# A change to a kernel

A Trainium2 kernel in raw Bass. Each change is traced through the code before it is run; then its result is given, and at the end why.

## The inputs

From the reference program:

~~~python
kernel_name = 'mk_gnn_preln_d1_gnn_r8_6d69e6'
~~~

The reference program's inputs, by name, type and shape:

~~~text
x: float32 [6250, 64]
src: int32 [200000]
dst: int32 [200000]
edge_attr_8: float32 [200000, 8]
L0_gnn_pp_W1: float32 [64, 64]
L0_gnn_pp_b1: float32 [64]
L0_gnn_pp_W2: float32 [64, 64]
L0_gnn_pp_b2: float32 [64]
L0_gnn_pi_W1: float32 [128, 64]
L0_gnn_pi_b1: float32 [64]
L0_gnn_pi_W2: float32 [64, 64]
L0_gnn_pi_b2: float32 [64]
L0_gnn_pi_W3: float32 [64, 512]
L0_gnn_ii_W1: float32 [64, 64]
L0_gnn_ii_b1: float32 [64]
L0_gnn_ii_W2: float32 [64, 64]
L0_gnn_ii_b2: float32 [64]
~~~

## The kernel

This version passes the check below. Parts that the changes do not touch are left out, as marked.

~~~python
from contextlib import ExitStack
import numpy as np
import concourse.bass as bass
from concourse import mybir
def program(nc, x, src, dst, edge_attr, pp_W1, pp_b1, pp_W2, pp_b2, pi_W1, pi_b1, pi_W2, pi_b2, pi_W3,
            ii_W1, ii_b1, ii_W2, ii_b2, out, u_tab, v_tab, loc_tab):
    f32, i32, u32, bf16 = mybir.dt.float32, mybir.dt.int32, mybir.dt.uint32, mybir.dt.bfloat16
    ALU, ACT, AX = mybir.AluOpType, mybir.ActivationFunctionType, mybir.AxisListType
    N, D = x.shape
    E, NB = edge_attr.shape
    P = 128
    EPS = 1e-5
    NPP = 50
    NP = N // NPP
    PAIRS = NPP // 2
    CHUNKS = [(q, min(4, PAIRS - q)) for q in range(0, PAIRS, 4)]
    NC = len(CHUNKS)
    HALF = 24
    X_CUTS = [0, 12, 24, 38, 50]
    ON_ACT = (2, 5, 6)
    TILES = 4
    GE = P * TILES
    FULL = E // GE
    PART = (E - FULL * GE) // TILES
    NG = FULL + 1
    RB = 4
    RQ = -(-NG // RB)
    W = P // 3
    BW = 512
    NBLK = -(-N // BW)
    F = NB * D
    FC = F // P
    NBT = TILES * NB
    QT = P // TILES
    UR = 8
    VR = 4
    HR = 4
    BR = 8
    BT = 4
    PIECE = 16
    PIECES = -(-FULL // PIECE)
    LD = 8
    UN = UR
    LOOP_END = NG // UN * UN
    VPR = 4
# ... lines 46 to 48 left out
    with ctx:
        def sb(name, shape, dt=f32):
            return ctx.enter_context(nc.sbuf_tensor(name, shape, dt))
        def sem(name):
            return ctx.enter_context(nc.semaphore(name))
        def sems(name, n):
            return [sem(f"{name}{i}") for i in range(n)]
        x_sb = sb("x_sb", [NP, NPP * D])
# ... lines 57 to 62 left out
        acc = acc_all[0:D + 1, :]
# ... lines 64 to 71 left out
        w_out = sb("w_out", [D + 1, D])
        z_bias = sb("z_bias", [P, 1])
# ... lines 74 to 97 left out
        iw1 = sb("iw1", [D, D])
        wraw = sb("wraw", [D, 3, D])
        w3 = sb("w3", [D, D * NB])
        wt = sb("wt", [D, 3, D])
        a12 = sb("a12", [D, 2, D])
        w3t = sb("w3t", [D, F])
        b2col = sb("b2col", [D, 1])
        pb1col = sb("pb1col", [D, 1])
        b2row = sb("b2row", [1, D])
        uvw = sb("uvw", [P, 2, P])
        stats = sb("stats", [NP, 7, NPP])
        rowst = sb("rowst", [RQ, 5, RB])
        span1 = sb("span1", [1, 1])
        ones1 = sb("ones1", [1, P])
        dst_raw = sb("dst_raw", [RQ, RB, GE], i32)
        loc_rows = sb("loc_rows", [RQ, RB, TILES, P], bf16)
        a_t = acc_all[:, 0:PAIRS * NP]
        v_parts = acc_all[0:NP, PAIRS * NP:PAIRS * NP + VPR * 12 * D].bitcast(bf16).rearrange(
            "p (r i w d) -> p r i w d", r=VPR, w=3, d=D)
        h_t = st_sb[:, :, 0:4 * NP]
        u_out = basis[0:NP, 8 * PIECE * NBT:8 * PIECE * NBT + NPP * D].rearrange("p (i d) -> p i d", d=D)
        v_rest = loc_bc[0:NP].rearrange("p r e -> p (r e)").bitcast(f32).rearrange("p (r i d) -> p r i d", r=2, d=D)
        node_area = o_sb[0:NP, :, :, :].rearrange("p a c e -> p (a c e)")
        xn = node_area[:, 0:NPP * D].rearrange("p (i d) -> p i d", d=D)
        bn = node_area[:, NPP * D:NPP * (D + 6)].rearrange("p (i s) -> p i s", s=6)
        spread_ps = ctx.enter_context(nc.psum_tensor("spread_ps", [P, TILES, FC * P], f32))
        bank = [spread_ps[:, i, :] for i in range(TILES)] + [
            ctx.enter_context(nc.psum_tensor(f"bank{i}", [P, 512], f32))[:, :] for i in range(TILES, 8)]
# ... lines 126 to 129 left out
        x_in = sems("x_in", len(X_CUTS) - 1)
        w1_in = sem("w1_in")
        w2_in = sem("w2_in")
        weights_in = sem("weights_in")
        padded = sem("padded")
        consts = sem("consts")
        rows_in = sem("rows_in")
        first = sem("first")
        var_made = sem("var_made")
        sq_done = sem("sq_done")
        scales = sem("scales")
        normed_v = sem("normed_v")
        normed_a = sem("normed_a")
        wprep_pe = sem("wprep_pe")
        wprep_act = sem("wprep_act")
        made = sem("made")
# ... lines 146 to 151 left out
        u_stored = sem("u_stored")
# ... lines 153 to 156 left out
        v_ready = sem("v_ready")
        v_stored = sems("v_stored", VPR)
# ... lines 159 to 165 left out
        acc_zero = sem("acc_zero")
# ... lines 167 to 207 left out
        y_ready = sem("y_ready")
        stored = sem("stored")
        block = ctx.enter_context(nc.Block())
        def nodes_of(c):
            q0, n = CHUNKS[c]
            return slice(2 * q0, 2 * (q0 + n)), 2 * n
        def ld_count(k):
            return 32 * (k // LD + 1)
        V_STORES = [16 * len(range(i, NC, VPR)) for i in range(VPR)]
        N_WEIGHTS = 8
        STEPS = range(NG + 5)
        def has(g):
            return 0 <= g < NG
        @block.sync
        def _(sp):
            xv = x.rearrange("(p i) d -> p (i d)", i=NPP)
            for k, (lo, hi) in enumerate(zip(X_CUTS, X_CUTS[1:])):
                sp.dma_start(x_sb[:, lo * D:hi * D], xv[:, lo * D:hi * D]).then_inc(x_in[k], 16)
            edges = edge_attr[0:FULL * GE, :].rearrange("(g p j) b -> p g (j b)", p=P, j=TILES)
            bv = basis[:, :].rearrange("p (g f) -> p g f", f=NBT)
            ids = lambda of: of[0:FULL * GE].rearrange("(g p j) -> p g j", p=P, j=TILES)
            src_to = src_e[:, :].rearrange("p (g j) -> p g j", j=TILES)
            dst_to = dst_e.rearrange("p (g j) -> p g j", j=TILES)
            rest = lambda of: of[FULL * GE:E].rearrange("(p j) -> p j", j=TILES)
            def cut_of(k):
                return slice(k * PIECE, min((k + 1) * PIECE, FULL))
            def load_src(k):
                sp.dma_start(src_to[:, cut_of(k), :], ids(src)[:, cut_of(k), :]).then_inc(ld[k % LD], 16)
            def load_basis(k):
                sp.dma_start(bv[:, cut_of(k), :], edges[:, cut_of(k), :]).then_inc(ld[k % LD], 16)
            def load_last():
                sp.dma_start(src_e[0:PART, FULL * TILES:], rest(src)).then_inc(last_in, 16)
                sp.dma_start(basis[0:PART, FULL * NBT:], edge_attr[FULL * GE:E, :].rearrange(
                    "(p j) b -> p (j b)", j=TILES)).then_inc(last_in, 16)
# ... lines 242 to 244 left out
                "(b q e) -> q b e", b=RB - 1, e=GE)).then_inc(rows_in, 16)
            sp.dma_start(dst_raw[0:FULL - whole, RB - 1, :], dst[whole * GE:FULL * GE].rearrange(
                "(q e) -> q e", e=GE)).then_inc(rows_in, 16)
            sp.dma_start(dst_raw[FULL - whole:FULL - whole + 1, RB - 1, 0:E - FULL * GE],
                         dst[FULL * GE:E].rearrange("(q e) -> q e", q=1)).then_inc(rows_in, 16)
            load_src(0)
            u_v = u_tab.rearrange("(p i) d -> p i d", i=NPP)
            v_v = v_tab.rearrange("(p i) w d -> p i (w d)", i=NPP)
            for c in range(NC):
                i, n = nodes_of(c)
                sp.wait_ge(u_ready, c + 1)
                sp.dma_start(u_v[:, i, :], u_out[:, i, :]).then_inc(u_stored, 16)
            sp.wait_ge(loc_made, 1)
            sp.dma_start(loc_tab.rearrange("(b q) e -> q b e", b=RB),
                         loc_rows[:, :, :, :].rearrange("q b j p -> q b (j p)")).then_inc(loc_stored, 16)
            load_basis(0)
            for c in range(NC):
                i, n = nodes_of(c)
                sp.wait_ge(v_ready, c + 1)
                sp.dma_start(v_v[:, i, :], v_parts[:, c % VPR, 0:n, :, :].rearrange("p i w d -> p i (w d)")
                             ).then_inc(v_stored[c % VPR], 16)
            sp.wait_ge(base_read, 1)
            sp.wait_ge(flag_ready, 1)
            is_fast = sp.value_load(fast[0:1, 0:1], min_val=0, max_val=1)
            for i in range(VPR):
                sp.wait_ge(v_stored[i], V_STORES[i])
            sp.wait_ge(loc_stored, 16)
            sp.wait_ge(u_stored, 16 * NC)
            with sp.If(is_fast):
                for n in range(NG):
                    if has(n):
                        g = n
                        k = g // PIECE + (2 if g >= PIECE else 1 + (g == 4))
                        if g % PIECE == 2 * (g < PIECE) + 2 * (g == 4) and k < PIECES:
                            if k >= LD:
                                sp.wait_ge(part1, k - LD + 1)
                            load_src(k)
                            load_basis(k)
                        if g == (PIECES - 2) * PIECE:
                            load_last()
                        start = sp.value_load(base_row[0:1, g:g + 1], min_val=0, max_val=N - W)
# ... lines 286 to 291 left out
                        sp.dma_start(v_win[:, g % VR, :], v_tab[bass.ds(start, W), :, :].rearrange("n w d -> w n d")
                                     ).then_inc(v_in[g % VR], 16)
            with sp.Else():
                for k in range(PIECES):
                    if k >= LD:
                        sp.wait_ge(ld[k % LD], ld_count(k - LD))
                    if k >= 1:
                        load_src(k)
                        load_basis(k)
                    sp.dma_start(dst_to[:, cut_of(k), :], ids(dst)[:, cut_of(k), :]).then_inc(cols_in, 16)
                load_last()
                sp.dma_start(dst_e[0:PART, FULL * TILES:], rest(dst)).then_inc(cols_in, 16)
            ov = out.rearrange("(p i) d -> p (i d)", i=NPP)
            cuts = [0, 3, 6, 7]
            for lo, hi in zip(cuts, cuts[1:]):
                cols = slice(lo * 8 * D, min(hi * 8, NPP) * D)
                sp.wait_ge(y_ready, hi)
                sp.dma_start(ov[:, cols], x_sb[:, cols]).then_inc(stored, 16)
            sp.wait_ge(stored, 48)
        @block.gpsimd
        def _(pool):
            nc.gpsimd.memset(w1[:], 0.0)
            nc.gpsimd.memset(dst_raw[:, RB - 1, :], N)
            pool.drain().then_inc(padded, 1)
            nc.gpsimd.memset(ident[:], 0.0)
            pool.drain()
            nc.gpsimd.affine_select(out=ident[:], in_=ident[:], compare_op=ALU.not_equal, fill=1.0, base=0,
                                    pattern=[[-1, P]], channel_multiplier=1)
            nc.gpsimd.memset(ones1[:], 1.0)
            nc.gpsimd.memset(uvw[:], 0.0)
            nc.gpsimd.iota(iota_i[:, 0:1], pattern=[[0, 1]], base=0, channel_multiplier=1)
            pool.drain().then_inc(consts, 1)
            nc.gpsimd.iota(iota_f[:], pattern=[[1, BW]], base=0, channel_multiplier=0,
                           allow_small_or_imprecise_dtypes=True)
            nc.gpsimd.memset(b_parts[:], 0.0)
            nc.gpsimd.memset(t_sb[:], 1.0)
            nc.gpsimd.memset(basis[:, FULL * NBT:], 0.0)
            nc.gpsimd.memset(src_e[:, FULL * TILES:], 0)
            nc.gpsimd.memset(dst_e[:, FULL * TILES:], N)
            pool.drain().then_inc(consts, 1)
            pool.wait_ge(flag_ready, 1)
            is_fast = pool.value_load(fast[0:1, 0:1], min_val=0, max_val=1)
            pool.wait_ge(u_stored, 16 * NC)
            with pool.If(is_fast):
                for g in range(NG):
                    k = g // PIECE
                    if g == FULL:
                        pool.wait_ge(last_in, 32)
                    if g % PIECE == 0:
                        pool.wait_ge(ld[k % LD], ld_count(k))
                    if g >= UR:
                        pool.wait_ge(s_ready, g - UR + 1)
                    for j in range(TILES):
                        pool.indirect_dma_start(
                            out=u_rows[:, g % UR, j, :], out_offset=None, in_=u_tab[:, :],
                            in_offset=bass.IndirectOffsetOnAxis(
                                ap=src_e[:, g * TILES + j:g * TILES + j + 1].bitcast(u32), axis=0),
                        ).then_inc(u_in[g % UR], 16)
            with pool.Else():
                for i in range(VPR):
                    pool.wait_ge(v_stored[i], V_STORES[i])
                v_lines = v_tab.rearrange("n w d -> n (w d)")
                with pool.Fori(0, NG) as g:
                    pool.wait_ge(g_idx, g + 1)
                    pool.sem_inc(held, 1)
                    for j in range(TILES):
                        pool.indirect_dma_start(
                            out=u_rows[:, 0, j, :], out_offset=None, in_=u_tab[:, :],
                            in_offset=bass.IndirectOffsetOnAxis(ap=idx_u[:, j:j + 1].bitcast(u32), axis=0),
                        ).then_inc(g_rows, 16)
                        pool.indirect_dma_start(
                            out=v_rows[:, j, :, :].rearrange("p w d -> p (w d)"), out_offset=None, in_=v_lines,
                            in_offset=bass.IndirectOffsetOnAxis(ap=idx_v[:, j:j + 1].bitcast(u32), axis=0),
                        ).then_inc(g_rows, 16)
        @block.scalar
        def _(act):
            col = lambda v: v.rearrange("(p a) -> p a", a=1)
            row = lambda v: v.rearrange("(a d) -> a d", a=1)
            twice = lambda v: v.rearrange("(a p c) -> a p c", a=1, c=1).to_broadcast([2, D, 1])
            for dest, source in [
                (wraw[:, 0, :], pp_W2), (wraw[:, 1:3, :], pi_W1.rearrange("(h k) d -> k h d", h=2)),
                (p2[:], pi_W2),
            ]:
                act.dma_start(dest, source).then_inc(w2_in, 16)
            act.wait_ge(padded, 1)
            for dest, source in [(w1[0:D, 0:D], pp_W1), (w1[D:P, D:P], pp_W1), (b1col[:], twice(pp_b1))]:
                act.dma_start(dest, source).then_inc(w1_in, 16)
            for dest, source in [
                (b2col[:], col(pp_b2)), (pb1col[:], col(pi_b1)), (b2row[:], row(pi_b2)), (w3[:], pi_W3),
                (iw1[:], ii_W1), (w_out[0:D, :], ii_W2), (w_out[D:D + 1, :], row(ii_b2)), (z_bias[:], twice(ii_b1)),
            ]:
                act.dma_start(dest, source).then_inc(weights_in, 16)
            x3 = x_sb[:, :].rearrange("p (i d) -> p i d", d=D)
            def root(h):
                i = (slice(0, HALF), slice(HALF, NPP))[h]
                act.wait_ge(var_made, h + 1)
                nc.scalar.activation(stats[:, 4, i], stats[:, 3, i], ACT.Sqrt).then_inc(sq_done, 1)
            def norm(c, h):
                act.wait_ge(scales, h + 1)
                i, n = nodes_of(c)
                for k in range(i.start, i.stop):
                    last = nc.scalar.activation(xn[:, k, :], x3[:, k, :], ACT.Identity, bias=stats[:, 6, k:k + 1],
                                                scale=stats[:, 5, k:k + 1])
                last.then_inc(normed_a, 1)
            def relu(c):
                n = CHUNKS[c][1] * NP
                act.wait_ge(ht_ps_ready, c + 1)
                if c >= 2:
                    act.wait_ge(a_ps_ready, c - 1)
                nc.scalar.activation(h_t[:, c % 2, 0:n], bank[c % 2][:, 0:n], ACT.Relu).then_inc(ht_ready, 1)
            def tanh(c):
                q0, n = CHUNKS[c]
                act.wait_ge(a_ps_ready, c + 1)
                nc.scalar.activation(a_t[:, q0 * NP:(q0 + n) * NP], bank[2 + c % 2][:, 0:n * NP], ACT.Tanh,
                                     bias=b1col[:, 0:1]).then_inc(a_ready, 1)
            act.wait_ge(wprep_pe, 1)
            nc.scalar.copy(wt[:].rearrange("p a d -> p (a d)"), bank[6][0:D, 0:3 * D]).then_inc(wprep_act, 1)
            act.wait_ge(wprep_pe, 2)
            nc.scalar.copy(a12[:].rearrange("p a d -> p (a d)"), bank[6][0:D, 0:2 * D]).then_inc(wprep_act, 1)
            act.wait_ge(wprep_pe, 3)
            nc.scalar.copy(uvw[0:D, 0, :], bank[6][0:D, 128:128 + P])
            nc.scalar.copy(uvw[D:P, 1, :], bank[6][D:P, 128:128 + P]).then_inc(wprep_act, 1)
            root(0)
            norm(2, 0)
            relu(0)
            relu(1)
            root(1)
            act.wait_ge(w1_in, 48)
            tanh(0)
            relu(2)
            norm(5, 1)
            tanh(1)
            relu(3)
            norm(6, 1)
            tanh(2)
            for c in range(4, NC):
                relu(c)
                tanh(c - 1)
            tanh(NC - 1)
            act.wait_ge(wprep_pe, 4)
            nc.scalar.copy(s_bias[:], bank[6][:, 0:1])
            nc.scalar.copy(w3t[:], bank[7][0:D, :]).then_inc(wprep_act, 1)
            act.wait_ge(rows_done, 1)
            for b in range(RB):
                nc.scalar.activation(loc_rows[:, b, :, :].rearrange("q a (j e) -> q a j e", j=TILES),
                                     dst_raw[:, b, :].rearrange("q (a e j) -> q a j e", a=TILES, j=TILES),
                                     ACT.Identity, bias=rowst[:, 4, b:b + 1])
            act.drain().then_inc(loc_made, 1)
            act.wait_ge(wprep_pe, 5)
            nc.scalar.copy(g_sb[:].rearrange("p c d -> p (c d)"), bank[7][:, 0:FC * D]).then_inc(wprep_act, 1)
            def v_one(c):
                n = 2 * CHUNKS[c][1]
                act.wait_ge(v_ps_ready, c + 1)
                if c >= VPR:
                    act.wait_ge(v_stored[c % VPR], 16 * (c // VPR))
                nc.scalar.copy(v_parts[:, c % VPR, 0:n, 0, :],
                               bank[c % 4][0:NP, 0:n * D].rearrange("p (i d) -> p i d", d=D)).then_inc(v_first, 1)
            def v_two(c):
                n = 2 * CHUNKS[c][1]
                act.wait_ge(v_rested, c + 1)
                nc.scalar.copy(v_parts[:, c % VPR, 0:n, 1, :], v_rest[:, c % 2, 0:n, :]).then_inc(v_second, 1)
            for c in range(NC + 1):
                if c < NC:
                    v_one(c)
                if c >= 1:
                    v_two(c - 1)
            act.wait_ge(flag_ready, 1)
            is_fast = act.value_load(fast[0:1, 0:1], min_val=0, max_val=1)
            def tanh_z(r):
                return nc.scalar.activation(tt_sb[:, r, :], z_ps, ACT.Tanh, bias=z_bias[:, 0:1])
            def copy_t(r):
                return nc.scalar.copy(t_sb[:, r, :, 0:D].rearrange("p (h q) c -> p q h c", h=2),
                                      t_ps.rearrange("p (q h c) -> p q h c", q=2, h=2))
            def copy_st(r):
                tiles = st_sb[:, r, :].rearrange("p (a q j e) -> p j q a e", a=TILES, q=2, j=2)
                for j in range(2):
                    part = slice(j * D, (j + 1) * D)
                    for h in range(2):
                        last = nc.scalar.activation(tiles[h * D:(h + 1) * D, j], s_ps[r][part].rearrange(
                            "p (q a e) -> p q a e", q=2, a=TILES), ACT.Identity, bias=s_bias[part, 0:1])
                return last
# ... lines 473 to 489 left out
            with act.Else():
                with act.Fori(0, NG) as g:
                    act.wait_ge(g_ps, g + 1)
                    copy_st(0)
                    act.drain().then_inc(g_st, 1)
                    act.wait_ge(g_z, g + 1)
                    tanh_z(0).then_inc(g_tt, 1)
                    act.wait_ge(g_tps, g + 1)
                    copy_t(0).then_inc(g_t, 1)
        @block.vector
        def _(dve):
            x3 = x_sb[:, :].rearrange("p (i d) -> p i d", d=D)
            def bn_stats(k):
                dve.wait_ge(x_in[k], 16)
                for i in range(X_CUTS[k], X_CUTS[k + 1]):
                    last = nc.vector.bn_stats(bn[:, i, :], x3[:, i, :])
                return last
            def variance(h):
                i = (slice(0, HALF), slice(HALF, NPP))[h]
                dve.drain()
                nc.vector.tensor_tensor(stats[:, 0, i], bn[:, i, 1], bn[:, i, 4], ALU.add)
                nc.vector.tensor_tensor(stats[:, 1, i], bn[:, i, 1], bn[:, i, 4], ALU.subtract)
                nc.vector.tensor_tensor(stats[:, 2, i], bn[:, i, 2], bn[:, i, 5], ALU.add)
                dve.drain()
                nc.vector.scalar_tensor_tensor(out=stats[:, 1, i], in0=stats[:, 1, i], scalar=0.25,
                                               in1=stats[:, 1, i], op0=ALU.mult, op1=ALU.mult)
                nc.vector.tensor_scalar(stats[:, 2, i], stats[:, 2, i], 1.0 / D, EPS, ALU.mult, ALU.add)
                dve.drain()
                nc.vector.tensor_tensor(stats[:, 3, i], stats[:, 2, i], stats[:, 1, i], ALU.add).then_inc(var_made, 1)
                nc.vector.tensor_scalar(stats[:, 0, i], stats[:, 0, i], 0.5, None, ALU.mult)
            def scale(h):
                i = (slice(0, HALF), slice(HALF, NPP))[h]
                dve.wait_ge(sq_done, h + 1)
                nc.vector.reciprocal(stats[:, 5, i], stats[:, 4, i])
                dve.drain()
                nc.vector.scalar_tensor_tensor(out=stats[:, 6, i], in0=stats[:, 0, i], scalar=-1.0,
                                               in1=stats[:, 5, i], op0=ALU.mult, op1=ALU.mult).then_inc(scales, 1)
            def norm(c):
                i, n = nodes_of(c)
                wide = [NP, n, D]
                nc.vector.tensor_tensor(xn[:, i, :], x3[:, i, :], stats[:, 0, i].unsqueeze(2).to_broadcast(wide),
                                        ALU.subtract)
                dve.drain()
                nc.vector.tensor_tensor(xn[:, i, :], xn[:, i, :], stats[:, 5, i].unsqueeze(2).to_broadcast(wide),
                                        ALU.mult).then_inc(normed_v, 1)
            def u_copy(c):
                i, n = nodes_of(c)
                dve.wait_ge(u_ps_ready, c + 1)
                nc.vector.tensor_copy(u_out[:, i, :], bank[4 + c % 2][0:NP, 0:n * D].rearrange(
                    "p (i d) -> p i d", d=D)).then_inc(u_ready, 1)
            bn_stats(0)
            bn_stats(1)
            variance(0)
            dve.wait_ge(consts, 1)
            nc.vector.tensor_copy(ident_b[:], ident[:])
            nc.vector.tensor_copy(iota_p[:, 0:1], iota_i[:, 0:1])
            nc.vector.tensor_scalar(iota_i[:, 1:2], iota_i[:, 0:1], NB - 1, None, ALU.bitwise_and)
            scale(0)
            norm(0)
            norm(1)
            bn_stats(2)
            bn_stats(3)
            variance(1)
            for k in (1, 2):
                nc.vector.tensor_scalar(iota_p[:, k:k + 1], iota_p[:, 0:1], float(k * W), float(W), ALU.is_ge,
                                        ALU.mult)
            nc.vector.tensor_copy(iota_8[:], iota_i[:, 1:2])
            scale(1)
            norm(3)
            norm(4)
            nc.vector.tensor_tensor(iota_p[:, 1:2], iota_p[:, 1:2], iota_p[:, 2:3], ALU.add)
            dve.wait_ge(rows_in, 48)
            nc.vector.tensor_reduce(out=rowst[:, 0, :], in_=dst_raw[:], axis=AX.X, op=ALU.min)
            u_copy(0)
            dve.drain()
            nc.vector.tensor_scalar(rowst[:, 2, :], rowst[:, 0, :], float(N - W), None, ALU.min)
            u_copy(1)
            dve.drain()
# ... lines 568 to 579 left out
            u_copy(3)
            dve.wait_ge(consts, 2)
            nc.vector.tensor_scalar(spread[:], iota_f[:, 0:NB].unsqueeze(2).to_broadcast([P, NB, D]),
                                    iota_8[:, 0:1], None, ALU.is_equal).then_inc(made, 1)
            u_copy(4)
            u_copy(5)
# ... lines 586 to 588 left out
            dve.drain()
            nc.vector.tensor_scalar(fast[:], span1[:, 0:1], float(W), None, ALU.is_lt).then_inc(flag_ready, 1)
            nc.vector.tensor_copy(base_row[:], bank[4][0:1, 0:NG]).then_inc(base_read, 1)
            dve.wait_ge(flag_ready, 1)
            is_fast = dve.value_load(fast[0:1, 0:1], min_val=0, max_val=1)
            def v_less(c):
                n = 2 * CHUNKS[c][1]
                dve.wait_ge(v_first, c + 1)
                if c >= 2:
                    dve.wait_ge(v_ready, c - 1)
                nc.vector.tensor_tensor(v_rest[:, c % 2, 0:n, :], bank[c % 4][0:NP, 0:n * D].rearrange(
                    "p (i d) -> p i d", d=D), v_parts[:, c % VPR, 0:n, 0, :], ALU.subtract).then_inc(v_rested, 1)
            def v_three(c):
                n = 2 * CHUNKS[c][1]
                dve.wait_ge(v_second, c + 1)
                nc.vector.tensor_tensor(v_parts[:, c % VPR, 0:n, 2, :], v_rest[:, c % 2, 0:n, :],
                                        v_parts[:, c % VPR, 0:n, 1, :], ALU.subtract).then_inc(v_ready, 1)
            for c in range(NC + 1):
                if c < NC:
# ... lines 608 to 610 left out
            def products(r):
                return nc.vector.tensor_tensor(
                    o_sb[:, r, :, :].rearrange("p c (j e) -> p j c e", j=TILES),
                    st_sb[:, r, :].rearrange("p (j e) -> p j e", j=TILES).unsqueeze(2).to_broadcast(
                        [P, TILES, FC, P]),
                    spread_ps[:, :, :].rearrange("p j (c e) -> p j c e", c=FC), ALU.mult)
            def span_of(k):
                return min(PIECE, NG - k * PIECE)
            def parts_of(k):
                return b_parts[:, k % 2 * PIECE:k % 2 * PIECE + span_of(k), :, :]
            def rest_of(k):
                return b_rest[:, 0:span_of(k), :, :]
            def basis_of(k):
                return basis[:, k * PIECE * NBT:(k * PIECE + span_of(k)) * NBT].rearrange(
                    "p (g t b) -> p g t b", t=TILES, b=NB)
            def split_first(k):
                dve.wait_ge(ld[k % LD], ld_count(k))
                if k == PIECES - 1:
                    dve.wait_ge(last_in, 32)
                if k >= 2:
                    dve.wait_ge(turned, (k - 1) * (PIECE // BT))
                nc.vector.tensor_copy(parts_of(k)[:, :, :, 0:NB], basis_of(k)).then_inc(part1, 1)
            def split_less(k):
                dve.wait_ge(part1, k + 1)
                nc.vector.tensor_tensor(rest_of(k), basis_of(k), parts_of(k)[:, :, :, 0:NB], ALU.subtract
                                        ).then_inc(part1r, 1)
            def split_second(k):
                dve.wait_ge(part1r, k + 1)
                nc.vector.tensor_copy(parts_of(k)[:, :, :, NB:2 * NB], rest_of(k)).then_inc(part2, 1)
            def split_third(k):
                dve.wait_ge(part2, k + 1)
                nc.vector.tensor_tensor(parts_of(k)[:, :, :, 2 * NB:3 * NB], rest_of(k),
                                        parts_of(k)[:, :, :, NB:2 * NB], ALU.subtract).then_inc(part3, 1)
            def turn(m):
                g = m * BT
                dve.wait_ge(part3, g // PIECE + 1)
                if g >= BR:
                    dve.wait_ge(spread_ready, g - BR + BT)
                nc.vector.transpose(
                    bt_sb[:, g % BR:g % BR + BT, :].rearrange("p g e -> p (g e)"),
                    b_parts[:, g % (2 * PIECE):g % (2 * PIECE) + BT, :, :].rearrange("p g t q -> p (g t q)")
                ).then_inc(turned, 1)
            def places():
                dve.wait_ge(loc_ps, 1)
                for a in range(TILES):
                    last = nc.vector.tensor_copy(loc_e[:, :].rearrange("p (g a) -> p a g", a=TILES)[:, a],
                                                 bank[4 + a][:, 0:NG])
                last.then_inc(loc_ready, 1)
            def pick_t(g):
                dve.wait_ge(loc_in[g % VR], 16 * (g // VR + 1))
                if g >= 2:
                    dve.wait_ge(s_ready, g - 1)
                nc.vector.tensor_scalar(hot_t[:, g % 2, :], loc_bc[0:3 * W, g % VR, :], iota_p[0:3 * W, 0:1], None,
                                        ALU.is_equal).then_inc(hot_t_ready, 1)
            def zero_sums():
                dve.wait_ge(v_ready, NC)
                for i in range(VPR):
                    dve.wait_ge(v_stored[i], V_STORES[i])
                nc.vector.memset(acc, 0.0).then_inc(acc_zero, 1)
            with dve.If(is_fast):
                split_first(0)
                split_less(0)
                split_second(0)
                split_third(0)
                turn(0)
                places()
                pick_t(0)
                zero_sums()
                for n in STEPS:
                    if n == 4:
                        dve.wait_ge(acc_zero, 1)
                    if has(n - 4):
                        g = n - 4
                        start = dve.value_load(base_row[0:1, g:g + 1], min_val=0, max_val=N - W)
# ... lines 685 to 687 left out
                        dve.wait_ge(seg_ready, g + 1)
                        nc.vector.tensor_tensor(window, window, seg_ps, ALU.add).then_inc(acc_done, 1)
                    k = n // PIECE + 1
                    if k < PIECES:
# ... lines 692 to 721 left out
                dve.wait_ge(acc_done, NG)
            with dve.Else():
                for k in range(PIECES - LD, PIECES):
                    dve.wait_ge(ld[k % LD], ld_count(k))
                dve.wait_ge(last_in, 32)
                dve.wait_ge(cols_in, 16 * (PIECES + 1))
                zero_sums()
                dve.wait_ge(acc_zero, 1)
                dve.sem_inc(g_seg, 1)
                with dve.Fori(0, NG) as g:
                    nc.vector.tensor_copy(idx_u[:], src_e[:, bass.ds(g * TILES, TILES)])
                    nc.vector.tensor_copy(dcur[:], dst_e[:, bass.ds(g * TILES, TILES)])
                    for a in range(TILES):
# ... lines 735 to 741 left out
                    dve.drain()
                    nc.vector.tensor_scalar(idx_v[:], dcur[:], float(N - 1), None, ALU.min).then_inc(g_idx, 1)
                    nc.vector.tensor_tensor(left, values, parts[:, :, 0:NB], ALU.subtract)
                    dve.drain()
# ... lines 746 to 760 left out
                    with dve.Fori(0, NBLK) as blk:
                        dve.wait_ge(g_seg, g * NBLK + blk + 1)
                        for j in range(TILES):
                            last = nc.vector.tensor_scalar(hot_blk[:, j, :], iota_f[:], dhot[:, j:j + 1], None,
# ... lines 765 to 767 left out
                        nc.vector.tensor_scalar(dhot[:], dhot[:], -float(BW), None, ALU.add)
                        dve.wait_ge(g_seg, g * NBLK + blk + 2)
                        block_sums = acc_all[0:D + 1, bass.ds(blk * BW, BW)]
                        nc.vector.tensor_tensor(block_sums, block_sums, blk_ps, ALU.add)
                        dve.drain()
            dve.drain().then_inc(acc_ready, 1)
            for c in range(7):
                n = min(8, NPP - 8 * c) * D
                dve.wait_ge(y_ps, c + 1)
                nc.vector.tensor_tensor(x_sb[:, c * 512:c * 512 + n], x_sb[:, c * 512:c * 512 + n],
                                        bank[c][0:NP, 0:n], ALU.add).then_inc(y_ready, 1)
        @block.tensor
        def _(pe):
            TWICE = (slice(0, D), slice(D, P))
            def transposes(c):
                q0, n = CHUNKS[c]
                if c in ON_ACT:
                    pe.wait_ge(normed_a, ON_ACT.index(c) + 1)
                else:
                    pe.wait_ge(normed_v, len([k for k in range(c) if k not in ON_ACT]) + 1)
                if c >= 2:
                    pe.wait_ge(ht_ready, c - 1)
                for q in range(n):
                    last = nc.tensor.transpose(
                        bank[c % 2][:, q * NP:(q + 1) * NP],
                        xn[:, 2 * (q0 + q):2 * (q0 + q) + 2, :].rearrange("p i d -> p (i d)"), ident[0:NP, 0:NP])
                last.then_inc(ht_ps_ready, 1)
            def layer1(c):
                n = CHUNKS[c][1] * NP
                pe.wait_ge(ht_ready, c + 1)
                if c >= 2:
                    pe.wait_ge(a_ready, c - 1)
                if c == 0:
                    pe.wait_ge(w1_in, 48)
                nc.tensor.matmul(bank[2 + c % 2][:, 0:n], w1[:], h_t[:, c % 2, 0:n], start=True,
                                 stop=True).then_inc(a_ps_ready, 1)
            def layer2(c, side, to):
                q0, n = CHUNKS[c]
                for q in range(n):
                    last = nc.tensor.matmul(
                        to[0:NP, q * 2 * D:(q + 1) * 2 * D].rearrange("p (i d) -> p i d", d=D),
                        a_t[:, (q0 + q) * NP:(q0 + q + 1) * NP], uvw[:, :, side * D:(side + 1) * D],
                        start=True, stop=True)
                return last
            def u_rows_of(c):
                pe.wait_ge(a_ready, c + 1)
                if c == 0:
                    pe.wait_ge(wprep_act, 3)
                if c >= 2:
                    pe.wait_ge(u_ready, c - 1)
                layer2(c, 0, bank[4 + c % 2]).then_inc(u_ps_ready, 1)
            def v_rows_of(c):
                if c >= 4:
                    pe.wait_ge(v_rested, c - 3)
                layer2(c, 1, bank[c % 4]).then_inc(v_ps_ready, 1)
            pe.wait_ge(consts, 1)
            pe.wait_ge(w2_in, 48)
            for k in range(3):
# ... lines 826 to 832 left out
            pe.wait_ge(wprep_act, 2)
            for half in TWICE:
                last = nc.tensor.matmul(bank[6][half, 128:128 + P], wt[:, 0, :],
                                        a12[:].rearrange("p a d -> p (a d)"), start=True, stop=True)
            last.then_inc(wprep_pe, 1)
            transposes(0)
            transposes(1)
            layer1(0)
            transposes(2)
            layer1(1)
            for c in range(3, NC + 2):
                if c < NC:
                    transposes(c)
                if c - 1 < NC:
                    layer1(c - 1)
                if c == 3:
                    u_rows_of(0)
                u_rows_of(c - 2)
            pe.wait_ge(weights_in, 16 * N_WEIGHTS)
            for half in TWICE:
                const = bank[6][half, 0:1]
# ... lines 854 to 861 left out
            pe.wait_ge(rows_done, 1)
            pe.wait_ge(u_ready, NC)
            for b in range(RB):
                n = min(RQ, NG - b * RQ)
# ... lines 866 to 889 left out
            pe.wait_ge(wprep_act, 5)
            pe.wait_ge(v_rested, NC)
            is_fast = pe.value_load(fast[0:1, 0:1], min_val=0, max_val=1)
            def has_group(n, u, lag, first, last_pass):
                if first:
                    return u >= lag
                return not last_pass or n + u - lag < NG
            def sum_v(u):
                for q in range(2):
                    for j in range(2):
                        tile = 2 * q + j
                        nc.tensor.matmul(
                            s_ps[u % 2][TWICE[j], q * P:(q + 1) * P].rearrange("k (a e) -> k a e", a=TILES),
                            v_win[:, u % VR, :],
                            hot_t[:, u % 2, :].rearrange("w (a t e) -> w t a e", a=TILES, t=TILES)[:, tile],
                            start=(q == 0), stop=False)
            def place_rows(rows, r, alone):
                for q in range(2):
                    last = nc.tensor.matmul(s_ps[r][:, q * P:(q + 1) * P],
                                            rows[:, 2 * q:2 * q + 2, :].rearrange("p j k -> p (j k)"), ident[:],
                                            start=alone and q == 0, stop=(q == 1))
                return last
            def spread_basis(r):
                for c in range(FC):
                    for a in range(TILES):
                        q = slice(QT * a, QT * a + 3 * NB)
                        last = nc.tensor.matmul(spread_ps[:, a, c * P:(c + 1) * P],
                                                spread[q, 2 * c:2 * c + 2, :].rearrange("p b k -> p (b k)"),
                                                bt_sb[q, r, :], start=True, stop=True)
                return last
            def z_group(r):
                for c in range(FC):
                    for h in range(2):
                        last = nc.tensor.matmul(z_ps[h * D:(h + 1) * D, 0:2 * P], g_sb[:, c, :],
                                                o_sb[:, r, c, 2 * h * P:(2 * h + 2) * P],
                                                start=(c == 0), stop=(c == FC - 1))
                return last
            def t_transposes(r):
                for q in range(2):
                    last = nc.tensor.transpose(t_ps[:, q * P:(q + 1) * P], tt_sb[:, r, q * P:(q + 1) * P], ident[:])
                return last
            def step(n, u, first, last_pass):
                def of(lag):
                    return has_group(n, u, lag, first, last_pass)
                def seen(lag, more=0):
                    return n + (u - lag + 1 + more)
# ... lines 936 to 976 left out
            with pe.Else():
                with pe.Fori(0, NG) as g:
# ... lines 979 to 988 left out
                    with pe.Fori(0, NBLK) as blk:
                        pe.wait_ge(g_hot, g * NBLK + blk + 1)
                        for j in range(TILES):
                            last = nc.tensor.matmul(blk_ps, t_sb[:, 0, j, :], hot_blk[:, j, :],
# ... lines 993 to 1002 left out
NAMES = ["x", "src", "dst", "edge_attr_8"] + ["L0_gnn_" + n for n in (
    "pp_W1", "pp_b1", "pp_W2", "pp_b2", "pi_W1", "pi_b1", "pi_W2", "pi_b2", "pi_W3", "ii_W1", "ii_b1", "ii_W2",
    "ii_b2")]
def kernel(**inputs):
# ... lines 1007 to 1010 left out
    aps = [nc.dram_tensor(n, arrays[n].shape, mybir.dt.from_np(arrays[n].dtype), kind="ExternalInput").ap()
# ... lines 1012 to 1014 left out
    out = nc.dram_tensor("out", (n_nodes, d), f32, kind="ExternalOutput").ap()
    u_tab = nc.dram_tensor("u_tab", (n_nodes, d), f32).ap()
    v_tab = nc.dram_tensor("v_tab", (n_nodes, 3, d), mybir.dt.bfloat16).ap()
    loc_tab = nc.dram_tensor("loc_tab", (392, 512), mybir.dt.bfloat16).ap()
# ... lines 1019 to 1022 left out
~~~

## The check

Each version is built for the chip and then run in the instruction-level simulator with its race detector on. The run must end, and the outputs must be finite and agree with the reference within bounds. A version can fail by a data race, a semaphore race, a deadlock, NaN or inf, wrong values, a read of memory that it has not written, or a refusal by the build. The simulator fills memory that was never written with NaN and refuses most reads of bytes that still belong to an earlier tile.

## Change 1, to the kernel above

~~~diff
--- before.py
+++ after.py
@@ -16,8 +16,9 @@
     CHUNKS = [(q, min(4, PAIRS - q)) for q in range(0, PAIRS, 4)]
     NC = len(CHUNKS)
     HALF = 24
-    X_CUTS = [0, 12, 24, 38, 50]
-    ON_ACT = (2, 5, 6)
+    X_CUTS = [0, 8, 24, 50]
+    ON_ACT = (5, 6)
+    SHARES = (slice(0, 112), slice(112, NP))
     TILES = 4
     GE = P * TILES
     FULL = E // GE
@@ -109,6 +110,7 @@
         rowst = sb("rowst", [RQ, 5, RB])
         span1 = sb("span1", [1, 1])
         ones1 = sb("ones1", [1, P])
+        zero1 = sb("zero1", [P, 1])
         dst_raw = sb("dst_raw", [RQ, RB, GE], i32)
         loc_rows = sb("loc_rows", [RQ, RB, TILES, P], bf16)
         a_t = acc_all[:, 0:PAIRS * NP]
@@ -135,8 +137,6 @@
         consts = sem("consts")
         rows_in = sem("rows_in")
         first = sem("first")
-        var_made = sem("var_made")
-        sq_done = sem("sq_done")
         scales = sem("scales")
         normed_v = sem("normed_v")
         normed_a = sem("normed_a")
@@ -213,7 +213,7 @@
             return slice(2 * q0, 2 * (q0 + n)), 2 * n
         def ld_count(k):
             return 32 * (k // LD + 1)
-        V_STORES = [16 * len(range(i, NC, VPR)) for i in range(VPR)]
+        V_STORES = [32 * len(range(i, NC, VPR)) for i in range(VPR)]
         N_WEIGHTS = 8
         STEPS = range(NG + 5)
         def has(g):
@@ -222,7 +222,8 @@
         def _(sp):
             xv = x.rearrange("(p i) d -> p (i d)", i=NPP)
             for k, (lo, hi) in enumerate(zip(X_CUTS, X_CUTS[1:])):
-                sp.dma_start(x_sb[:, lo * D:hi * D], xv[:, lo * D:hi * D]).then_inc(x_in[k], 16)
+                for some in SHARES:
+                    sp.dma_start(x_sb[some, lo * D:hi * D], xv[some, lo * D:hi * D]).then_inc(x_in[k], 16)
             edges = edge_attr[0:FULL * GE, :].rearrange("(g p j) b -> p g (j b)", p=P, j=TILES)
             bv = basis[:, :].rearrange("p (g f) -> p g f", f=NBT)
             ids = lambda of: of[0:FULL * GE].rearrange("(g p j) -> p g j", p=P, j=TILES)
@@ -248,34 +249,46 @@
             sp.dma_start(dst_raw[FULL - whole:FULL - whole + 1, RB - 1, 0:E - FULL * GE],
                          dst[FULL * GE:E].rearrange("(q e) -> q e", q=1)).then_inc(rows_in, 16)
             load_src(0)
+            col = lambda v: v.rearrange("(p a) -> p a", a=1)
+            row = lambda v: v.rearrange("(a d) -> a d", a=1)
+            twice = lambda v: v.rearrange("(a p c) -> a p c", a=1, c=1).to_broadcast([2, D, 1])
+            for dest, source in [
+                (b2col[:], col(pp_b2)), (pb1col[:], col(pi_b1)), (b2row[:], row(pi_b2)), (w3[:], pi_W3),
+                (iw1[:], ii_W1), (w_out[0:D, :], ii_W2), (w_out[D:D + 1, :], row(ii_b2)), (z_bias[:], twice(ii_b1)),
+            ]:
+                sp.dma_start(dest, source).then_inc(weights_in, 16)
+            load_basis(0)
+            load_src(1)
+            load_basis(1)
             u_v = u_tab.rearrange("(p i) d -> p i d", i=NPP)
             v_v = v_tab.rearrange("(p i) w d -> p i (w d)", i=NPP)
             for c in range(NC):
                 i, n = nodes_of(c)
                 sp.wait_ge(u_ready, c + 1)
-                sp.dma_start(u_v[:, i, :], u_out[:, i, :]).then_inc(u_stored, 16)
+                for some in SHARES:
+                    sp.dma_start(u_v[some, i, :], u_out[some, i, :]).then_inc(u_stored, 16)
             sp.wait_ge(loc_made, 1)
             sp.dma_start(loc_tab.rearrange("(b q) e -> q b e", b=RB),
                          loc_rows[:, :, :, :].rearrange("q b j p -> q b (j p)")).then_inc(loc_stored, 16)
-            load_basis(0)
             for c in range(NC):
                 i, n = nodes_of(c)
                 sp.wait_ge(v_ready, c + 1)
-                sp.dma_start(v_v[:, i, :], v_parts[:, c % VPR, 0:n, :, :].rearrange("p i w d -> p i (w d)")
-                             ).then_inc(v_stored[c % VPR], 16)
+                for some in SHARES:
+                    sp.dma_start(v_v[some, i, :], v_parts[some, c % VPR, 0:n, :, :].rearrange("p i w d -> p i (w d)")
+                                 ).then_inc(v_stored[c % VPR], 16)
             sp.wait_ge(base_read, 1)
             sp.wait_ge(flag_ready, 1)
             is_fast = sp.value_load(fast[0:1, 0:1], min_val=0, max_val=1)
             for i in range(VPR):
                 sp.wait_ge(v_stored[i], V_STORES[i])
             sp.wait_ge(loc_stored, 16)
-            sp.wait_ge(u_stored, 16 * NC)
+            sp.wait_ge(u_stored, 32 * NC)
             with sp.If(is_fast):
                 for n in range(NG):
                     if has(n):
                         g = n
-                        k = g // PIECE + (2 if g >= PIECE else 1 + (g == 4))
-                        if g % PIECE == 2 * (g < PIECE) + 2 * (g == 4) and k < PIECES:
+                        k = g // PIECE + 2
+                        if g % PIECE == 0 and k < PIECES:
                             if k >= LD:
                                 sp.wait_ge(part1, k - LD + 1)
                             load_src(k)
@@ -295,7 +308,7 @@
                 for k in range(PIECES):
                     if k >= LD:
                         sp.wait_ge(ld[k % LD], ld_count(k - LD))
-                    if k >= 1:
+                    if k >= 2:
                         load_src(k)
                         load_basis(k)
                     sp.dma_start(dst_to[:, cut_of(k), :], ids(dst)[:, cut_of(k), :]).then_inc(cols_in, 16)
@@ -306,8 +319,9 @@
             for lo, hi in zip(cuts, cuts[1:]):
                 cols = slice(lo * 8 * D, min(hi * 8, NPP) * D)
                 sp.wait_ge(y_ready, hi)
-                sp.dma_start(ov[:, cols], x_sb[:, cols]).then_inc(stored, 16)
-            sp.wait_ge(stored, 48)
+                for some in SHARES:
+                    sp.dma_start(ov[some, cols], x_sb[some, cols]).then_inc(stored, 16)
+            sp.wait_ge(stored, 96)
         @block.gpsimd
         def _(pool):
             nc.gpsimd.memset(w1[:], 0.0)
@@ -318,6 +332,7 @@
             nc.gpsimd.affine_select(out=ident[:], in_=ident[:], compare_op=ALU.not_equal, fill=1.0, base=0,
                                     pattern=[[-1, P]], channel_multiplier=1)
             nc.gpsimd.memset(ones1[:], 1.0)
+            nc.gpsimd.memset(zero1[:], 0.0)
             nc.gpsimd.memset(uvw[:], 0.0)
             nc.gpsimd.iota(iota_i[:, 0:1], pattern=[[0, 1]], base=0, channel_multiplier=1)
             pool.drain().then_inc(consts, 1)
@@ -331,7 +346,7 @@
             pool.drain().then_inc(consts, 1)
             pool.wait_ge(flag_ready, 1)
             is_fast = pool.value_load(fast[0:1, 0:1], min_val=0, max_val=1)
-            pool.wait_ge(u_stored, 16 * NC)
+            pool.wait_ge(u_stored, 32 * NC)
             with pool.If(is_fast):
                 for g in range(NG):
                     k = g // PIECE
@@ -365,8 +380,6 @@
                         ).then_inc(g_rows, 16)
         @block.scalar
         def _(act):
-            col = lambda v: v.rearrange("(p a) -> p a", a=1)
-            row = lambda v: v.rearrange("(a d) -> a d", a=1)
             twice = lambda v: v.rearrange("(a p c) -> a p c", a=1, c=1).to_broadcast([2, D, 1])
             for dest, source in [
                 (wraw[:, 0, :], pp_W2), (wraw[:, 1:3, :], pi_W1.rearrange("(h k) d -> k h d", h=2)),
@@ -376,16 +389,7 @@
             act.wait_ge(padded, 1)
             for dest, source in [(w1[0:D, 0:D], pp_W1), (w1[D:P, D:P], pp_W1), (b1col[:], twice(pp_b1))]:
                 act.dma_start(dest, source).then_inc(w1_in, 16)
-            for dest, source in [
-                (b2col[:], col(pp_b2)), (pb1col[:], col(pi_b1)), (b2row[:], row(pi_b2)), (w3[:], pi_W3),
-                (iw1[:], ii_W1), (w_out[0:D, :], ii_W2), (w_out[D:D + 1, :], row(ii_b2)), (z_bias[:], twice(ii_b1)),
-            ]:
-                act.dma_start(dest, source).then_inc(weights_in, 16)
             x3 = x_sb[:, :].rearrange("p (i d) -> p i d", d=D)
-            def root(h):
-                i = (slice(0, HALF), slice(HALF, NPP))[h]
-                act.wait_ge(var_made, h + 1)
-                nc.scalar.activation(stats[:, 4, i], stats[:, 3, i], ACT.Sqrt).then_inc(sq_done, 1)
             def norm(c, h):
                 act.wait_ge(scales, h + 1)
                 i, n = nodes_of(c)
@@ -404,6 +408,8 @@
                 act.wait_ge(a_ps_ready, c + 1)
                 nc.scalar.activation(a_t[:, q0 * NP:(q0 + n) * NP], bank[2 + c % 2][:, 0:n * NP], ACT.Tanh,
                                      bias=b1col[:, 0:1]).then_inc(a_ready, 1)
+            act.wait_ge(consts, 1)
+            nc.scalar.activation(zero1[0:1, 0:1], zero1[0:1, 0:1], ACT.Tanh)
             act.wait_ge(wprep_pe, 1)
             nc.scalar.copy(wt[:].rearrange("p a d -> p (a d)"), bank[6][0:D, 0:3 * D]).then_inc(wprep_act, 1)
             act.wait_ge(wprep_pe, 2)
@@ -411,19 +417,16 @@
             act.wait_ge(wprep_pe, 3)
             nc.scalar.copy(uvw[0:D, 0, :], bank[6][0:D, 128:128 + P])
             nc.scalar.copy(uvw[D:P, 1, :], bank[6][D:P, 128:128 + P]).then_inc(wprep_act, 1)
-            root(0)
-            norm(2, 0)
             relu(0)
             relu(1)
-            root(1)
             act.wait_ge(w1_in, 48)
             tanh(0)
             relu(2)
-            norm(5, 1)
             tanh(1)
             relu(3)
+            norm(5, 1)
+            tanh(2)
             norm(6, 1)
-            tanh(2)
             for c in range(4, NC):
                 relu(c)
                 tanh(c - 1)
@@ -455,6 +458,10 @@
                     v_one(c)
                 if c >= 1:
                     v_two(c - 1)
+            act.wait_ge(v_ready, NC)
+            for i in range(VPR):
+                act.wait_ge(v_stored[i], V_STORES[i])
+            nc.scalar.copy(acc, zero1[0:D + 1, 0:1].to_broadcast([D + 1, NBLK * BW])).then_inc(acc_zero, 1)
             act.wait_ge(flag_ready, 1)
             is_fast = act.value_load(fast[0:1, 0:1], min_val=0, max_val=1)
             def tanh_z(r):
@@ -500,7 +507,7 @@
         def _(dve):
             x3 = x_sb[:, :].rearrange("p (i d) -> p i d", d=D)
             def bn_stats(k):
-                dve.wait_ge(x_in[k], 16)
+                dve.wait_ge(x_in[k], 32)
                 for i in range(X_CUTS[k], X_CUTS[k + 1]):
                     last = nc.vector.bn_stats(bn[:, i, :], x3[:, i, :])
                 return last
@@ -515,12 +522,10 @@
                                                in1=stats[:, 1, i], op0=ALU.mult, op1=ALU.mult)
                 nc.vector.tensor_scalar(stats[:, 2, i], stats[:, 2, i], 1.0 / D, EPS, ALU.mult, ALU.add)
                 dve.drain()
-                nc.vector.tensor_tensor(stats[:, 3, i], stats[:, 2, i], stats[:, 1, i], ALU.add).then_inc(var_made, 1)
+                nc.vector.tensor_tensor(stats[:, 3, i], stats[:, 2, i], stats[:, 1, i], ALU.add)
                 nc.vector.tensor_scalar(stats[:, 0, i], stats[:, 0, i], 0.5, None, ALU.mult)
-            def scale(h):
-                i = (slice(0, HALF), slice(HALF, NPP))[h]
-                dve.wait_ge(sq_done, h + 1)
-                nc.vector.reciprocal(stats[:, 5, i], stats[:, 4, i])
+                dve.drain()
+                nc.vector.tensor_scalar(stats[:, 5, i], stats[:, 3, i], -0.5, None, ALU.mult)
                 dve.drain()
                 nc.vector.scalar_tensor_tensor(out=stats[:, 6, i], in0=stats[:, 0, i], scalar=-1.0,
                                                in1=stats[:, 5, i], op0=ALU.mult, op1=ALU.mult).then_inc(scales, 1)
@@ -540,23 +545,23 @@
             bn_stats(0)
             bn_stats(1)
             variance(0)
+            norm(0)
+            norm(1)
+            norm(2)
+            bn_stats(2)
+            variance(1)
+            norm(3)
+            norm(4)
             dve.wait_ge(consts, 1)
             nc.vector.tensor_copy(ident_b[:], ident[:])
             nc.vector.tensor_copy(iota_p[:, 0:1], iota_i[:, 0:1])
             nc.vector.tensor_scalar(iota_i[:, 1:2], iota_i[:, 0:1], NB - 1, None, ALU.bitwise_and)
-            scale(0)
-            norm(0)
-            norm(1)
-            bn_stats(2)
-            bn_stats(3)
-            variance(1)
+            dve.drain()
             for k in (1, 2):
                 nc.vector.tensor_scalar(iota_p[:, k:k + 1], iota_p[:, 0:1], float(k * W), float(W), ALU.is_ge,
                                         ALU.mult)
             nc.vector.tensor_copy(iota_8[:], iota_i[:, 1:2])
-            scale(1)
-            norm(3)
-            norm(4)
+            dve.drain()
             nc.vector.tensor_tensor(iota_p[:, 1:2], iota_p[:, 1:2], iota_p[:, 2:3], ALU.add)
             dve.wait_ge(rows_in, 48)
             nc.vector.tensor_reduce(out=rowst[:, 0, :], in_=dst_raw[:], axis=AX.X, op=ALU.min)
@@ -662,11 +667,6 @@
                     dve.wait_ge(s_ready, g - 1)
                 nc.vector.tensor_scalar(hot_t[:, g % 2, :], loc_bc[0:3 * W, g % VR, :], iota_p[0:3 * W, 0:1], None,
                                         ALU.is_equal).then_inc(hot_t_ready, 1)
-            def zero_sums():
-                dve.wait_ge(v_ready, NC)
-                for i in range(VPR):
-                    dve.wait_ge(v_stored[i], V_STORES[i])
-                nc.vector.memset(acc, 0.0).then_inc(acc_zero, 1)
             with dve.If(is_fast):
                 split_first(0)
                 split_less(0)
@@ -675,7 +675,6 @@
                 turn(0)
                 places()
                 pick_t(0)
-                zero_sums()
                 for n in STEPS:
                     if n == 4:
                         dve.wait_ge(acc_zero, 1)
@@ -725,7 +724,6 @@
                     dve.wait_ge(ld[k % LD], ld_count(k))
                 dve.wait_ge(last_in, 32)
                 dve.wait_ge(cols_in, 16 * (PIECES + 1))
-                zero_sums()
                 dve.wait_ge(acc_zero, 1)
                 dve.sem_inc(g_seg, 1)
                 with dve.Fori(0, NG) as g:
~~~

### Trace

1. The hunks, in order.
 - Constants: `X_CUTS = [0, 8, 24, 50]`, `ON_ACT = (5, 6)`, new `SHARES`.
 - New SBUF `zero1` [P, 1]. Semaphores `var_made` and `sq_done` are removed.
 - `V_STORES` goes from 16 to 32 per store.
 - SP: x loads are split in two. Weight loads move here from ACT. `load_basis(0)`, `load_src(1)` and `load_basis(1)` come earlier. The `u_tab`, `v_tab` and `out` stores are split in two. The `u_stored` wait becomes `32 * NC`, and the fast and slow piece schedules change.
 - SP tail: `stored` is awaited at 96.
 - Pool: memset of `zero1`, and the `u_stored` wait.
 - ACT: weight loads and `root` are removed, a small Tanh on `zero1` is added, norms are reordered, and `acc` is zeroed with a copy that increments `acc_zero`.
 - DVE: `x_in` is awaited at 32, `scale` is folded into `variance` with new arithmetic, norms and iota work are reordered, and `zero_sums` is removed.

2. x loads. `X_CUTS` gives three semaphores, each with 2 × 16 = 32. `bn_stats` has `dve.wait_ge(x_in[k], 32)`, the full total for k = 0, 1, 2. `HALF` is 24, so `variance(0)` after pieces 0 and 1 covers nodes 0 to 23. `variance(1)` after piece 2 covers 24 to 49. This closes.

3. Chunk counts. NPP = 50 gives PAIRS = 25 and chunks starting at 0, 4, ..., 24, so NC = 7. Chunks 0, 1, 2 cover nodes 0 to 23. DVE now runs `norm(0)` to `norm(4)`, five increments of `normed_v`. PE asks for c + 1 for c = 0 to 4, and `normed_a` 1 and 2 for chunks 5 and 6. ACT issues `norm(5, 1)` after `relu(3)` and before `tanh(2)`. Could that form a cycle? `norm(5)` waits on `scales` 2, which DVE gives in `variance(1)`, before any `u_copy` and with only `x_in` waits ahead of it. PE `transposes(5)` needs `normed_a` 1 and `ht_ready` 4, and `relu(3)` precedes. No cycle.

4. Weights on SP. `weights_in` still gets 8 × 16 = 128, and PE waits for `16 * N_WEIGHTS`. `col`, `row` and `twice` are defined in the SP block. `twice` stays in ACT for `b1col`. Closed.

5. Piece schedule. loc_tab has 392 = RB·RQ rows, so RQ = 98 and NG is 389 to 392. PIECES is then 25. Pieces 0 and 1 are loaded up front. In the fast loop g = 0 gives k = 2, g = 16 gives k = 3, g = 96 gives k = 8 with the `part1` wait at 1, and g = 352 gives k = 24. Every piece is loaded once. The slow path starts at k = 2. Does the early `load_basis(1)` touch `u_out`? `u_out` starts at column `8 * PIECE * NBT`; pieces 0 and 1 end at `2 * PIECE * NBT`. Disjoint.

6. u stores. Two DMAs per chunk, total 32 · 7 = 224. SP and Pool both wait for `32 * NC` = 224. Both only use the total. The output stores total 3 · 2 · 16 = 96, matching `sp.wait_ge(stored, 96)`.

7. v stores. `for some in SHARES:` now issues two DMAs per chunk, each `.then_inc(v_stored[c % VPR], 16)`. The final totals are 64, 64, 64, 32, which match the new `V_STORES` in SP, Pool and the new ACT waits. The intermediate wait in `v_one` is not in the diff: `act.wait_ge(v_stored[c % VPR], 16 * (c // VPR))`.
 - c = 0 to 3: no wait.
 - c = 4: ring slot 0, wait for 16. Chunk 0 contributes 16 for the first 112 partitions and 16 for the rest, 32 in all.
 - c = 5 and c = 6: the same on slots 1 and 2, again 16 of 32.
 Who satisfies the value 16? Either DMA, or a mixture. The Trainium skill's DMA page says that each transfer's +1 writes come from engines that finish independently, and that two DMAs in flight sharing one semaphore let a threshold pass before the earlier one has landed. One queue does not fix this.

8. Does another chain cover that gap? Before writing `v_parts[:, 0, ...]` for c = 4, ACT waits for `v_ps_ready` 5. PE reaches it after `v_rested` 1, which is DVE's read of the PSUM bank for chunk 0. ACT's own preceding `v_two(3)` waits on `v_rested` 4. None of these follows a completion on `v_stored[0]`. So the wait for 16 is ambiguous, and ACT's overwrite of slot 0 is unordered with the DMA of the other share still reading it. The old code had one DMA per chunk, and chunk 4's store is only issued after `v_ready` 5, so 16 had a single source. The fault is new and present for c = 4, 5, 6.

9. `zero1`. Pool writes it before the drain that gives `consts` 1, and ACT waits for `consts` 1. The Tanh of 0 in place leaves 0. The later read by `nc.scalar.copy(acc, ...)` follows `act.drain().then_inc(loc_made, 1)`. Before it come `v_ready` 7 and all the `V_STORES`, which cover PE reads of `a_t`, DVE's `v_three` and the stores. DVE waits for `acc_zero` 1 at n = 4 and in the slow path before its first sum. The width of `acc_all` is declared in a line left out; `block_sums` reaches `NBLK * BW`, the width used here. Nothing against it.

10. New arithmetic. Formerly row 5 was the reciprocal of the square root of row 3 (variance plus EPS). Now it is `nc.vector.tensor_scalar(stats[:, 5, i], stats[:, 3, i], -0.5, None, ALU.mult)`, which is −0.5 times the variance. Is there any later root? `root` is removed and row 4 is no longer written. For variance 1 the scale is −0.5 where 1 is required. Both DVE's `norm` and ACT's use row 5, and row 6 is derived from it, so all normalised nodes have wrong sign and size. The tanh layer passes that on. Finite, but wrong; it would show only in the comparison at the end.

11. DVE reordering. Drains separate row 3, row 5 and row 6. `iota_i[:, 1:2]` and `iota_p` are separated by the new drains, and `consts` 1 is awaited before `ident` is read. Closed.

12. Weighing. Two faults stand. The values are wrong on every schedule (step 10), but are only seen after the run ends. The wait for 16 in `v_one(4)` is in the program on every schedule too, on both paths, before the `If`. The race detector meets it during the run. The first thing wrong there is the wait itself, since increments of either of two unordered DMAs meet it; the overwrite of `v_parts` follows from it. The forecast is a semaphore race, with a data race on `v_parts` as the near alternative and wrong values behind both.

Verdict before the run: it fails with a semaphore race (chance of passing: 2 in 100).

### Result

The version failed with a semaphore race.

~~~text
SemaphoreRace: Activation (I-12212) waits for semaphore $128 v_stored0 >= 16, which can be met by SP (I-98) (incremented it to 16) and also by SP (I-99) (incremented it to 32): on hardware the wait may pass after either.
~~~

## Trying a fix

Step 7 found this fault: Activation's wait for v_stored0 at 16 is v_one(4), while SP's I-98 and I-99 are chunk 0's two share stores, so either supplies the 16; all 32 must be counted. Slots 1 and 2 share the slip. The separate slip of step 10, ALU.mult for the power, is mended too.

~~~diff
--- before.py
+++ after.py
@@ -447,5 +447,5 @@
                 act.wait_ge(v_ps_ready, c + 1)
                 if c >= VPR:
-                    act.wait_ge(v_stored[c % VPR], 16 * (c // VPR))
+                    act.wait_ge(v_stored[c % VPR], 32 * (c // VPR))
                 nc.scalar.copy(v_parts[:, c % VPR, 0:n, 0, :],
                                bank[c % 4][0:NP, 0:n * D].rearrange("p (i d) -> p i d", d=D)).then_inc(v_first, 1)
@@ -526,5 +526,5 @@
                 nc.vector.tensor_scalar(stats[:, 0, i], stats[:, 0, i], 0.5, None, ALU.mult)
                 dve.drain()
-                nc.vector.tensor_scalar(stats[:, 5, i], stats[:, 3, i], -0.5, None, ALU.mult)
+                nc.vector.tensor_scalar(stats[:, 5, i], stats[:, 3, i], -0.5, None, ALU.pow)
                 dve.drain()
                 nc.vector.scalar_tensor_tensor(out=stats[:, 6, i], in0=stats[:, 0, i], scalar=-1.0,
~~~

The wait for 32 needs both shares of the slot's earlier chunk, and the next stores to that slot come only after v_ready for the new chunk, so nothing else can meet it and it cannot deadlock. The power of -0.5 restores the reciprocal root without root or scale. The new risks are the build's support for ALU.pow, its accuracy, and a wait in a left-out line. These leave a pass likely. Chance of passing: 88 in 100.

The patched version was refused by the build.

~~~text
DOES NOT COMPILE: (TensorScalarPtr: I-16991)Source Kernel "kernel:"File "kernel.py",line 528 [INTERNAL_ERROR] [NCC_IXCG864] ISA check failed
 6# 0x000055FD52C7E59B in bin/walrus_driver
[cut]
~~~

### A second try, on top of the first

The first try's semaphore cause is not contradicted, but its patch fell short: the build refused its second edit, so this result leaves the wait of 32 untested. Counted from the hunk header for `variance`, line 528 is the `tensor_scalar` that writes row 5, where the patch put ALU.pow; I-16991 failed the ISA check there. With ALU.mult that line gives -0.5 times row 3, wrong as step 10 found. A repair has to supply one over the root of row 3 from operations that the build takes. The kernel before the change used the Sqrt activation and the Vector reciprocal, with var_made and sq_done between them. Only these return. Both roots go before Activation's small Tanh, where they wait on nothing but Vector's variance, and the folded `variance`, new order and split transfers stay.

~~~diff
--- before.py
+++ after.py
@@ -138,4 +138,6 @@
         rows_in = sem("rows_in")
         first = sem("first")
+        var_made = sem("var_made")
+        sq_done = sem("sq_done")
         scales = sem("scales")
         normed_v = sem("normed_v")
@@ -409,4 +411,7 @@
                 nc.scalar.activation(a_t[:, q0 * NP:(q0 + n) * NP], bank[2 + c % 2][:, 0:n * NP], ACT.Tanh,
                                      bias=b1col[:, 0:1]).then_inc(a_ready, 1)
+            for h, i in enumerate((slice(0, HALF), slice(HALF, NPP))):
+                act.wait_ge(var_made, h + 1)
+                nc.scalar.activation(stats[:, 4, i], stats[:, 3, i], ACT.Sqrt).then_inc(sq_done, 1)
             act.wait_ge(consts, 1)
             nc.scalar.activation(zero1[0:1, 0:1], zero1[0:1, 0:1], ACT.Tanh)
@@ -523,8 +528,9 @@
                 nc.vector.tensor_scalar(stats[:, 2, i], stats[:, 2, i], 1.0 / D, EPS, ALU.mult, ALU.add)
                 dve.drain()
-                nc.vector.tensor_tensor(stats[:, 3, i], stats[:, 2, i], stats[:, 1, i], ALU.add)
+                nc.vector.tensor_tensor(stats[:, 3, i], stats[:, 2, i], stats[:, 1, i], ALU.add).then_inc(var_made, 1)
                 nc.vector.tensor_scalar(stats[:, 0, i], stats[:, 0, i], 0.5, None, ALU.mult)
                 dve.drain()
-                nc.vector.tensor_scalar(stats[:, 5, i], stats[:, 3, i], -0.5, None, ALU.pow)
+                dve.wait_ge(sq_done, h + 1)
+                nc.vector.reciprocal(stats[:, 5, i], stats[:, 4, i])
                 dve.drain()
                 nc.vector.scalar_tensor_tensor(out=stats[:, 6, i], in0=stats[:, 0, i], scalar=-1.0,
~~~

Sqrt and reciprocal built before and give the original scale; each crossing has its own count, 1 then 2. Vector reaches both variances with only x_in and sq_done ahead of them, and Activation reaches the roots after DMA issues and `padded`, so no cycle forms. The wait for 32 stays. The risk is a left-out line that clashes with the change, such as another partial v_stored wait or an ordering that the new places no longer give. Chance of passing: 86 in 100.

The patched version passed the check.

The run confirms both waits and roots together: the 32 in `v_one` cures the semaphore race, and row 5 is again one over the root of row 3. Neither hunk was tested alone, and the patched version was not run on a chip. It gives up a root free of Activation: Vector now waits for `sq_done` inside `variance`, and Activation's `wprep_act` copies wait behind both roots, so behind every x load.

## Why change 1 failed

The deciding rule comes from the message: a wait that either of two unordered increments can meet is a race. In the kernel before the change one DMA per chunk raised the semaphore. Chunk 4's store comes only after `v_ready` 5, behind this wait, so 16 had one source.

The build's refusal of the first try adds a second point: an operation has to be one that the ISA check takes for its instruction, besides giving the right value. The one-operation power on row 5 failed the ISA check, while the Sqrt activation and the Vector `reciprocal` passed it.

On a chip the result could be wrong too. The Trainium skill's DMA page says that two DMAs in flight on one semaphore can fill a count before either has fully landed. ACT could then overwrite slot 0 of `v_parts` while a share still reads it, and `v_tab` could get wrong rows (not run).

The trace in hindsight. The forecast was right. Step 7 decided it, by setting the unchanged 16 against 32 per chunk.

Step 8 is false in "ACT's own preceding `v_two(3)` waits on `v_rested` 4". The loop runs `v_one(c)` before `v_two(c - 1)`, so `v_two(2)`, with `v_rested` 3, precedes `v_one(4)`. The conclusion stands, since neither follows a store's completion.

Step 10's second fault, row 5 as −0.5 times row 3, was never judged by a run: the first stopped at the race before its outputs were compared, and both tries replaced the line. The patched version has the root and the `reciprocal` back. Step 9 leaned on the left-out width of `acc_all`; the pass of the patched version, which keeps that copy, gives nothing against it.

To carry over. When one DMA is split into several on the same semaphore, recompute every wait on that semaphore, including intermediate waits in other engines' blocks that the diff does not show, so that each counts every part of each transfer that it has to cover. An increment that a wait does not count is safe when it is ordered after the wait, or after the increments that the wait counts.
